# A change to a kernel

A Trainium2 kernel in Tile for eight cores. Each change is traced through the code before it is run; then its result is given, and at the end why.

## The inputs

From the reference program:

~~~python
kernel_name = 'mk_xattn_ffn_d1_seqx_r4_a4951e'
~~~

The reference program's inputs, by name, type and shape, before any split over the cores:

~~~text
x: bfloat16 [32, 112, 512]
ctx_512: bfloat16 [32, 375, 128]
L0_xattn_Wq: bfloat16 [512, 512]
L0_xattn_Wkv_expand: bfloat16 [1024, 128]
L0_xattn_Wout: bfloat16 [512, 512]
L0_ffn_gate_w: bfloat16 [8, 512]
L0_ffn_expert_fc1: bfloat16 [8, 352, 512]
L0_ffn_expert_fc2: bfloat16 [8, 352, 512]
L0_ffn_expert_proj: bfloat16 [8, 512, 352]
L0_ffn_shared_fc1: bfloat16 [1408, 512]
L0_ffn_shared_fc2: bfloat16 [1408, 512]
L0_ffn_shared_proj: bfloat16 [512, 1408]
L0_ffn_shared_gate_w: bfloat16 [1, 512]
~~~

## The kernel

This version passes the check below.

~~~python
import contextlib
import concourse.bass as bass
from concourse import mybir
from concourse.libnrt import PhysicalAddress, get_dma_mask_from_physical, logical_to_physical_core_id
BF = mybir.dt.bfloat16
F32 = mybir.dt.float32
U32 = mybir.dt.uint32
ACT = mybir.ActivationFunctionType
ALU = mybir.AluOpType
AX = mybir.AxisListType
CAP = 160
FULL = 448
NB = 4
S = 112
D8 = ("core_a", "core_b", "hbm")
def input_shard_spec():
    return {
        "x": (D8, None, None),
        "ctx_512": (D8, None, None),
        "L0_ffn_expert_fc1": (D8, None, None),
        "L0_ffn_expert_fc2": (D8, None, None),
        "L0_ffn_expert_proj": (None, D8, None),
        "L0_ffn_shared_fc1": (D8, None),
        "L0_ffn_shared_fc2": (D8, None),
        "L0_ffn_shared_proj": (D8, None),
    }
def kernel(tc, ins, outs):
    nc = tc.nc
    x, ctx = ins["x"], ins["ctx_512"]
    Wq, Wkv, Wout = ins["L0_xattn_Wq"], ins["L0_xattn_Wkv_expand"], ins["L0_xattn_Wout"]
    gw, sgw = ins["L0_ffn_gate_w"], ins["L0_ffn_shared_gate_w"]
    ef1, ef2, ep = ins["L0_ffn_expert_fc1"], ins["L0_ffn_expert_fc2"], ins["L0_ffn_expert_proj"]
    sf1, sf2, sp = ins["L0_ffn_shared_fc1"], ins["L0_ffn_shared_fc2"], ins["L0_ffn_shared_proj"]
    out = outs[0]
    xs_d = nc.dram_tensor("xs_d", [8 * FULL, 512], BF)
    o_d = nc.dram_tensor("o_d", [8 * FULL, 512], BF)
    cnt = [0]
    def evac(o, i):
        cnt[0] += 1
        if cnt[0] % 2:
            nc.scalar.copy(o, i)
        else:
            nc.vector.tensor_copy(o, i)
    with (
        tc.sbuf_pool(name="const", bufs=1) as cp,
        tc.sbuf_pool(name="wts", bufs=1) as wp,
        tc.psum_pool(name="ps", bufs=8) as pp,
        contextlib.ExitStack() as stack,
    ):
        def mmtile(shape, dt=F32):
            return pp.tile(shape, dt, name="mm", tag="mm", bufs=8)
        evA = wp.tile([128, 8, 2, 4, 176], BF, name="evA")
        evB = wp.tile([128, 8, 2, 4, 352], BF, name="evB")
        evC = wp.tile([128, 8, 4, 3, 2, 64], BF, name="evC")
        evD = wp.tile([128, 8, 11, 64], BF, name="evD")
        evL = wp.tile([128, 2, 4, 3, 128], BF, name="evL")
        ident = cp.tile([128, 128], BF, name="ident")
        ones = cp.tile([128, 128], BF, name="ones")
        triu = cp.tile([S, S], BF, name="triu")
        iota8 = cp.tile([S, 8], F32, name="iota8")
        iotaE = cp.tile([S, 8], F32, name="iotaE")
        xsb = cp.tile([S, NB, 512], BF, name="xsb")
        gwT = cp.tile([128, 4, 9], BF, name="gwT")
        oh = cp.tile([S, NB, 2, 8], F32, name="oh")
        msel = cp.tile([S, NB, 8], BF, name="msel")
        top = cp.tile([S, NB, 8], F32, name="top")
        tix = cp.tile([S, NB, 8], U32, name="tix")
        tixf = cp.tile([S, NB, 2], F32, name="tixf")
        lg = cp.tile([S, NB, 9], F32, name="lg")
        pos = cp.tile([S, NB, 8], F32, name="pos")
        jk = cp.tile([S, NB, 2, 8], F32, name="jk")
        slf = cp.tile([S, NB, 2], F32, name="slf")
        exw = cp.tile([S, NB, 8], F32, name="exw")
        es = cp.tile([S, NB, 1], F32, name="es")
        wts = cp.tile([S, NB, 2], F32, name="wts")
        sig = cp.tile([S, NB, 1], F32, name="sig")
        slot = cp.tile([S, NB, 2], U32, name="slot")
        halfc = cp.tile([S, 2], F32, name="halfc")
        nc.vector.memset(halfc[:], -0.5)
        def rstd_of(stat_in, n, pool, tag, bufs=1):
            st = pool.tile([S, n, 6], F32, name="st" + tag, bufs=bufs)
            mv = pool.tile([S, n, 2], F32, name="mv" + tag, bufs=bufs)
            rs = pool.tile([S, n, 1], F32, name="rs" + tag, bufs=bufs)
            for i in range(n):
                nc.vector.bn_stats(st[:, i, :], stat_in[i])
                nc.vector.bn_aggr(mv[:, i, :], st[:, i, :])
            nc.gpsimd.tensor_scalar_add(rs[:], mv[:, :, 1:2], 1e-5)
            nc.gpsimd.tensor_tensor(rs[:, :, 0], rs[:, :, 0], halfc[:, 0:n], ALU.pow)
            return mv, rs
        if True:
            stack2 = stack.enter_context(contextlib.ExitStack())
            ap = stack2.enter_context(tc.sbuf_pool(name="attn", bufs=1))
            ctxT = ap.tile([128, FULL], BF, name="ctxT")
            wkT = ap.tile([128, 1024], BF, name="wkT")
            woT = ap.tile([128, 4, 512], BF, name="woT")
            qT = ap.tile([128, 4, FULL], BF, name="qT")
            kT = ap.tile([128, 4, FULL], BF, name="kT")
            vv = ap.tile([S, NB, 16, 33], BF, name="vv")
            E = ap.tile([128, 16, S], BF, name="E")
            mask4 = ap.tile([S, 1, S], BF, name="mask4")
            Mt = [ap.tile([S, 128], BF, name="Mt%d" % b) for b in range(NB)]
            mp = stack.enter_context(tc.sbuf_pool(name="mid", bufs=1, side="right", reuse_waits="tile"))
            wq2 = mp.tile([128, 2, 4, 512], BF, name="wq2", tag="tx")
            xnT = mp.tile([128, 4, FULL], BF, name="xnT", tag="txn")
            rawB = mp.tile([88, 2, 4, 512], BF, name="rawB", tag="ths", padded_shape=[128, 2, 4, 616])
            wor = mp.tile([128, 4, 512], BF, name="wor", tag="two")
            sp_ = stack2.enter_context(tc.sbuf_pool(name="start", bufs=1))
            stack.enter_context(tc.manual_schedule())
            def raw(shape, name):
                return sp_.tile(shape, BF, name=name)
            wqr, wqT = wq2[:, 0], wq2[:, 1]
            ctxr = raw([S, NB, 128], "ctxr")
            wkr = raw([128, 8, 128], "wkr")
            xns = [sp_.tile([S, 512], BF, name="xn", tag="xn", bufs=4) for b in range(NB)]
            rawA = raw([88, 2, 2, 512], "rawA")
            mnA = raw([128, 2, 4, 176], "mnA")
            gr = sp_.tile([S, 512], BF, name="gr", tag="xn", bufs=4)
            rawC = raw([128, 4, 352], "rawC")
            rawD = raw([128, 4, 128], "rawD")
            rawE = raw([64, 8, 48], "rawE")
            rawF = raw([64, 3, 8, 16], "rawF")
            mnB = raw([128, 2, 4, 352], "mnB")
            mnC = raw([128, 4, 3, 2, 64], "mnC")
            mnD = raw([128, 11, 64], "mnD")
            xv = x[:, :, :].rearrange("b p c -> p b c")
            wqv = Wq[:, :].rearrange("(k p) c -> p k c", p=128)
            nc.sync.dma_start(out=xsb[:, 0:2], in_=xv[:, 0:2])
            nc.scalar.dma_start(out=wkr[:], in_=Wkv[:, :].rearrange("(k p) c -> p k c", p=128))
            nc.sync.dma_start(out=ctxr[:], in_=ctx[:, 0:S, :].rearrange("b p c -> p b c"))
            nc.scalar.dma_start(out=wqr[:, :, 0:256], in_=wqv[:, :, 0:256])
            nc.sync.dma_start(out=xsb[:, 2:4], in_=xv[:, 2:4])
            nc.scalar.dma_start(out=wqr[:, :, 256:512], in_=wqv[:, :, 256:512])
            nc.sync.dma_start(out=rawA[:, 0], in_=sf1[:, :].rearrange("(k p) c -> p k c", p=88))
            nc.sync.dma_start(out=rawA[:, 1], in_=sf2[:, :].rearrange("(k p) c -> p k c", p=88))
            for f, wsrc in enumerate((ef1, ef2)):
                nc.sync.dma_start(out=rawB[:, f], in_=wsrc[0, :, :].rearrange("(k p) c -> p k c", p=88))
            nc.sync.dma_start(out=wor[:], in_=Wout[:, :].rearrange("(k p) c -> p k c", p=128))
            for e2 in range(2):
                nc.sync.dma_start(out=rawC[64 * e2:64 * e2 + 64],
                                  in_=ep[:, :, :].rearrange("(a t) c f -> t c a f", t=2)[e2])
            spv = sp[:, :].rearrange("c (r f) -> c r f", r=8)
            nc.sync.dma_start(out=rawD[0:64], in_=spv[:, 0:4, 0:128])
            nc.sync.dma_start(out=rawD[64:128], in_=spv[:, 4:8, 0:128])
            nc.sync.dma_start(out=rawE[:], in_=spv[:, :, 128:176])
            nc.sync.dma_start(out=gr[0:8, :], in_=gw[:, :])
            nc.sync.dma_start(out=gr[8:9, :], in_=sgw[:, :])
            nc.vector.memset(ones[:], 1.0)
            nc.gpsimd.affine_select(out=ident[:], in_=ones[:], pattern=[[-1, 128]], compare_op=ALU.is_equal,
                                    fill=0.0, base=0, channel_multiplier=1)
            wt = mmtile([128, 512])
            for _ in range(32):
                nc.tensor.matmul(wt[:, 0:128], ones[:], ones[:], start=True, stop=True)
            nc.vector.memset(mnD[:], 0.0)
            nc.vector.memset(mask4[:], 0.0)
            nc.vector.memset(E[:], 0.0)
            nc.vector.memset(vv[:, :, :, 32:33], 1.0)
            nc.gpsimd.affine_select(out=mask4[:], in_=mask4[:], pattern=[[0, 1], [-1, S]], compare_op=ALU.is_ge,
                                    fill=-1e30, base=0, channel_multiplier=1)
            cc_block = contextlib.ExitStack()
            cc = cc_block.enter_context(tc.collective(replica_groups=[list(range(8))],
                                                      shared_outs=[evA[:], evB[:], evC[:], evD[:]], sems=4))
            def send(i, ev, o, m):
                cc.remote_dma_broadcast_einops(o, m, remote_sem=cc.sems[i], repeat="R p f -> S p R f")
                cc.wait_inc(cc.sems[i], 16, acquire=[ev[:]])
            for p in range(2):
                mv, rs = rstd_of([xsb[:, 2 * p, :], xsb[:, 2 * p + 1, :]], 2, sp_, "1_%d" % p)
                for i in range(2):
                    b = 2 * p + i
                    nc.vector.tensor_scalar(xns[b][:], xsb[:, b, :], mv[:, i, 0:1], rs[:, i, :], ALU.subtract, ALU.mult)
            for b in range(NB):
                nc.gpsimd.tensor_copy(Mt[b][:, 0:S], mask4[:, 0, :])
            nc.gpsimd.affine_select(out=E[:], in_=E[:], pattern=[[0, 16], [-1, S]], compare_op=ALU.not_equal,
                                    fill=1.0, base=0, channel_multiplier=1)
            nc.gpsimd.affine_select(out=E[:], in_=E[:], pattern=[[-1, 16], [0, S]], compare_op=ALU.not_equal,
                                    fill=1.0, base=-S, channel_multiplier=1)
            def tr_half(src, dst, h, copy):
                t = mmtile([128, 1024], BF)
                for c2 in range(2):
                    cc_ = h * 2 + c2
                    for k in range(4):
                        o = c2 * 512 + k * 128
                        nc.tensor.transpose(t[:, o:o + 128], src[:, k, cc_ * 128:cc_ * 128 + 128], ident[:])
                copy(dst[:, 2 * h:2 * h + 2, :].rearrange("p a b -> p (a b)"), t[:])
            t = mmtile([128, 1024], BF)
            for k in range(8):
                nc.tensor.transpose(t[:, k * 128:k * 128 + 128], wkr[:, k, :], ident[:])
            nc.scalar.copy(wkT[:], t[:])
            t = mmtile([128, 1024], BF)
            for b in range(NB):
                nc.tensor.transpose(t[:, b * S:b * S + S], ctxr[:, b, :], ident[0:S, 0:S])
            nc.scalar.copy(ctxT[:], t[:, 0:448])
            tr_half(wqr, wqT, 0, nc.scalar.copy)
            tr_half(wqr, wqT, 1, nc.scalar.copy)
            for g in range(4):
                t = mmtile([128, 512])
                nc.tensor.matmul(t[:, 0:448], wkT[:, g * 128:g * 128 + 128], ctxT[:], start=True, stop=True)
                nc.vector.tensor_copy(kT[:, g, :], t[:, 0:448])
            def xn_t(b):
                t = mmtile([128, 1024], BF)
                for c in range(4):
                    nc.tensor.transpose(t[:, c * S:c * S + S], xns[b][:, c * 128:c * 128 + 128], ident[0:S, 0:S])
                nc.scalar.copy(xnT[:, :, b * S:(b + 1) * S], t[:, 0:448].rearrange("p (a q) -> p a q", a=4))
            xn_t(0)
            xn_t(1)
            for f in range(2):
                t = mmtile([128, 1024], BF)
                for c in range(4):
                    for k in range(2):
                        o = c * 176 + k * 88
                        nc.tensor.transpose(t[:, o:o + 88], rawA[:, f, k, c * 128:c * 128 + 128], ident[0:88, 0:88])
                (nc.vector.tensor_copy if f else nc.scalar.copy)(mnA[:, f].rearrange("p a b -> p (a b)"), t[:, 0:704])
            send(0, evA, evA[:].rearrange("p r a b c -> p r (a b c)"), mnA[:].rearrange("p a b c -> p (a b c)"))
            xn_t(2)
            xn_t(3)
            for g in range(4):
                t = mmtile([128, 512])
                for c in range(4):
                    nc.tensor.matmul(t[:, 0:448], wqT[:, c, g * 128:g * 128 + 128], xnT[:, c, :], start=c == 0, stop=c == 3)
                nc.scalar.mul(qT[:, g, :], t[:, 0:448], 1.0 / (32.0 ** 0.5))
            def fill_v(b):
                t = mmtile([S, 512])
                nc.tensor.matmul(t[:], ctxT[:, b * S:b * S + S], wkT[:, 512:1024], start=True, stop=True)
                nc.scalar.copy(vv[:, b, :, 0:32], t[:].rearrange("p (h d) -> p h d", h=16))
            nc.gpsimd.affine_select(out=triu[:], in_=ones[0:S, 0:S], pattern=[[1, S]], compare_op=ALU.is_gt,
                                    fill=0.0, base=0, channel_multiplier=-1)
            nc.gpsimd.iota(iota8[:], [[1, 8]], base=0, channel_multiplier=0, allow_small_or_imprecise_dtypes=True)
            nc.gpsimd.iota(iotaE[:], [[FULL, 8]], base=0, channel_multiplier=0, allow_small_or_imprecise_dtypes=True)
            nc.gpsimd.tensor_copy(rawF[:].rearrange("p l r i -> p r l i"), rawE[:].rearrange("p r (l i) -> p r l i", l=3))
            for k in range(2):
                nc.sync.dma_start(
                    out=xs_d[:, :].rearrange("(e r) c -> e r c", e=8)[:, 80 * k:80 * k + 80, :].rearrange("e p c -> p e c"),
                    in_=mnD[0:80].rearrange("p a b -> p (a b)")[:, 0:512].rearrange("p (o c) -> p o c", o=1).to_broadcast([80, 8, 512]))
            def fill_b(f, h):
                def go():
                    t = mmtile([128, 1024], BF)
                    for c2 in range(2):
                        c = h * 2 + c2
                        for k in range(4):
                            o = c2 * 352 + k * 88
                            nc.tensor.transpose(t[:, o:o + 88], rawB[:, f, k, c * 128:c * 128 + 128], ident[0:88, 0:88])
                    nc.scalar.copy(mnB[:, f, 2 * h:2 * h + 2, :].rearrange("p a b -> p (a b)"), t[:, 0:704])
                    if f == 1 and h == 1:
                        send(1, evB, evB[:].rearrange("p r a b c -> p r (a b c)"), mnB[:].rearrange("p a b c -> p (a b c)"))
                return go
            def fill_c(h):
                def go():
                    t = mmtile([128, 1024], BF)
                    for a2_ in range(2):
                        a = h * 2 + a2_
                        for ch in range(3):
                            o = a2_ * 384 + ch * 128
                            b0 = (0, 128, 224)[ch]
                            nc.tensor.transpose(t[:, o:o + 128], rawC[:, a, b0:b0 + 128], ident[:])
                    nc.vector.tensor_copy(mnC[:, 2 * h:2 * h + 2].rearrange("p a b c d -> p (a b c d)"), t[:, 0:768])
                    nc.vector.memset(mnC[0:32, 2 * h:2 * h + 2, 2, :, :], 0.0)
                    if h == 1:
                        send(2, evC, evC[:].rearrange("p r a b c d -> p r (a b c d)"), mnC[:].rearrange("p a b c d -> p (a b c d)"))
                return go
            def fill_d():
                t = mmtile([128, 1024], BF)
                for j in range(4):
                    nc.tensor.transpose(t[:, j * 128:j * 128 + 128], rawD[:, j, :], ident[:])
                for l in range(3):
                    nc.tensor.transpose(t[:, 512 + l * 64:576 + l * 64], rawF[:, l].rearrange("p r i -> p (r i)"), ident[0:64, 0:64])
                tv = t[:, 0:512].rearrange("p (j h c) -> p j h c", j=4, h=2)
                nc.scalar.copy(mnD[:, 0:4, :], tv[:, :, 0, :])
                nc.scalar.copy(mnD[:, 4:8, :], tv[:, :, 1, :])
                nc.scalar.copy(mnD[:, 8:11, :], t[:, 512:704].rearrange("p (l c) -> p l c", l=3))
                send(3, evD, evD[:].rearrange("p r a b -> p r (a b)"), mnD[:].rearrange("p a b -> p (a b)"))
            def fill_g():
                t = mmtile([128, 1024], BF)
                for c in range(4):
                    nc.tensor.transpose(t[:, c * 16:c * 16 + 9], gr[0:9, c * 128:c * 128 + 128], ident[0:9, 0:9])
                nc.scalar.copy(gwT[:], t[:, 0:64].rearrange("p (c n) -> p c n", c=4)[:, :, 0:9])
            fills = [fill_b(0, 0), fill_b(0, 1), fill_b(1, 0), fill_b(1, 1),
                     lambda: tr_half(wor, woT, 0, nc.scalar.copy), lambda: tr_half(wor, woT, 1, nc.vector.tensor_copy),
                     fill_c(0), fill_c(1), fill_d, fill_g]
            def fill():
                if fills:
                    fills.pop(0)()
            a2 = stack2.enter_context(tc.sbuf_pool(name="att2", bufs=2))
            MTs, PTs, AOs, AOTs, nrm = {}, {}, {}, {}, {}
            def toks(b):
                return slice(b * S, (b + 1) * S)
            def st_a(b):
                for t2 in range(2):
                    sps = [mmtile([S, 512]) for jj in range(2)]
                    for jj in range(2):
                        nc.tensor.matmul(sps[jj][:, 0:448], ident[0:S, 0:S], mask4[:].to_broadcast([S, 4, S]),
                                         start=True, stop=False, skip_group_check=True)
                    for g in range(4):
                        for jj in range(2):
                            r = slice(32 * (2 * t2 + jj), 32 * (2 * t2 + jj) + 32)
                            nc.tensor.matmul(sps[jj][:, g * S:g * S + S], qT[r, g, toks(b)], kT[r, g, toks(b)],
                                             start=False, stop=g == 3, skip_group_check=True)
                    for jj in range(2):
                        c0 = S + 8 * t2 + 4 * jj
                        nc.vector.tensor_reduce(
                            out=Mt[b][:, c0:c0 + 4],
                            in_=sps[jj][:, 0:448].rearrange("p (g k) -> p g k", g=4),
                            axis=AX.X, op=ALU.max, negate=True)
            def st_bt(b):
                t = mmtile([128, 1024], BF)
                nc.tensor.transpose(t[:, 0:S], Mt[b][:], ident[0:S, 0:S])
                MTs[b] = a2.tile([128, S], BF, name="MT", bufs=3)
                nc.scalar.copy(MTs[b][:], t[:, 0:S])
            def st_be(b):
                PT = PTs[b] = a2.tile([S, 16, S], BF, name="PT", bufs=3)
                for t2 in range(2):
                    sps = [mmtile([S, 512]) for jj in range(2)]
                    for jj in range(2):
                        for g in range(4):
                            h = (2 * t2 + jj) * 4 + g
                            nc.tensor.matmul(sps[jj][:, g * S:g * S + S], E[:, h, :], MTs[b][:],
                                             start=g == 0, stop=False, skip_group_check=True)
                    for g in range(4):
                        for jj in range(2):
                            r = slice(32 * (2 * t2 + jj), 32 * (2 * t2 + jj) + 32)
                            nc.tensor.matmul(sps[jj][:, g * S:g * S + S], kT[r, g, toks(b)], qT[r, g, toks(b)],
                                             start=False, stop=g == 3, skip_group_check=True)
                    for jj in range(2):
                        j = 2 * t2 + jj
                        nc.scalar.activation(PT[:, 4 * j:4 * j + 4, :].rearrange("p g q -> p (g q)"),
                                             sps[jj][:, 0:448], ACT.Exp)
            def st_c(b):
                AO = AOs[b] = a2.tile([S, 16, 32], BF, name="AO", bufs=3)
                for hf in range(2):
                    t = mmtile([S, 512])
                    tv = t[:, 0:264].rearrange("p (h d) -> p h d", h=8)
                    for h8 in range(8):
                        h = hf * 8 + h8
                        hp = (h % 4) * 4 + h // 4
                        nc.tensor.matmul(tv[:, h8, :], PTs[b][:, hp, :], vv[:, b, h, :], start=True, stop=True,
                                         skip_group_check=True)
                    rc = a2.tile([S, 8, 1], F32, name="rc")
                    nc.vector.reciprocal(rc[:], tv[:, :, 32:33])
                    nc.vector.tensor_tensor(AO[:, hf * 8:hf * 8 + 8, :], tv[:, :, 0:32], rc[:].to_broadcast([S, 8, 32]), ALU.mult)
            def st_dt(b):
                t = mmtile([128, 1024], BF)
                for g in range(4):
                    nc.tensor.transpose(t[:, g * S:g * S + S], AOs[b][:, 4 * g:4 * g + 4, :], ident[0:S, 0:S])
                AOTs[b] = a2.tile([128, 4, S], BF, name="AOT")
                nc.scalar.copy(AOTs[b][:], t[:, 0:448].rearrange("p (a q) -> p a q", a=4))
            def st_dw(b):
                t = mmtile([S, 512])
                for g in range(4):
                    nc.tensor.matmul(t[:], AOTs[b][:, g, :], woT[:, g, :], start=g == 0, stop=g == 3)
                nc.vector.tensor_tensor(x2[:, b, :], t[:], xsb[:, b, :], ALU.add)
                mv, rs = rstd_of([x2[:, b, :]], 1, a2, "2_%d" % b, 1)
                nrm[b] = (mv, rs)
            def st_dn(b):
                mv, rs = nrm[b]
                nc.vector.tensor_scalar(xn2s[b], x2[:, b, :], mv[:, 0, 0:1], rs[:, 0, :], ALU.subtract, ALU.mult)
            def st_et(b):
                t = mmtile([128, 1024], BF)
                for c in range(4):
                    nc.tensor.transpose(t[:, c * S:c * S + S], xn2s[b][:, c * 128:c * 128 + 128], ident[0:S, 0:S])
                nc.scalar.copy(xn2T[:, :, toks(b)], t[:, 0:448].rearrange("p (a q) -> p a q", a=4))
            def st_er(b):
                t = mmtile([S, 512])
                for c in range(4):
                    nc.tensor.matmul(t[:, 0:9], xn2T[:, c, toks(b)], gwT[:, c, :], start=c == 0, stop=c == 3)
                nc.vector.tensor_copy(lg[:, b, :], t[:, 0:9])
                nc.vector.max(top[:, b, :], lg[:, b, 0:8])
                nc.vector.max_index(tix[:, b, :], top[:, b, :], lg[:, b, 0:8])
            scat = []
            def route_a(p):
                bs = slice(2 * p, 2 * p + 2)
                nc.vector.tensor_copy(tixf[:, bs, :], tix[:, bs, 0:2])
                for k in range(2):
                    nc.vector.tensor_tensor(oh[:, bs, k, :], tixf[:, bs, k:k + 1].to_broadcast([S, 2, 8]),
                                            iota8[:].rearrange("p (o e) -> p o e", o=1).to_broadcast([S, 2, 8]), ALU.is_equal)
                nc.vector.tensor_tensor(msel[:, bs, :], oh[:, bs, 0, :], oh[:, bs, 1, :], ALU.add)
            def route_b(p):
                bs = slice(2 * p, 2 * p + 2)
                t = mmtile([S, 512])
                for i in range(2):
                    b = 2 * p + i
                    for bb in range(b + 1):
                        nc.tensor.matmul(t[:, 8 * i:8 * i + 8], triu[:] if bb == b else ones[0:S, 0:S], msel[:, bb, :],
                                         start=bb == 0, stop=bb == b, skip_group_check=True)
                nc.vector.tensor_tensor(pos[:, bs, :], t[:, 0:16].rearrange("p (b e) -> p b e", b=2),
                                        iotaE[:].rearrange("p (o e) -> p o e", o=1).to_broadcast([S, 2, 8]), ALU.add)
                for k in range(2):
                    nc.vector.tensor_tensor(jk[:, bs, k, :], oh[:, bs, k, :], pos[:, bs, :], ALU.mult)
                nc.vector.tensor_reduce(out=slf[:, bs, :], in_=jk[:, bs], axis=AX.X, op=ALU.add)
                nc.vector.tensor_copy(slot[:, bs, :], slf[:, bs, :])
                for b in (2 * p, 2 * p + 1):
                    for k in range(2):
                        ins_ = nc.gpsimd.indirect_dma_start(out=xs_d[:, :], out_offset=bass.IndirectOffsetOnAxis(ap=slot[:, b, k:k + 1], axis=0),
                                                            in_=xn2s[b], in_offset=None)
                        ins_ = getattr(ins_, "ins", ins_)
                        for o_ in scat:
                            tc.declare_no_dep(ins_, o_, reason="the scatters write distinct rows")
                        scat.append(ins_)
            def left_fc():
                for f in range(2):
                    for c in range(4):
                        nc.gpsimd.tensor_copy(evL[:, f, c].rearrange("p l (r i) -> p r l i", r=8),
                                              evA[:, :, f, c, 128:176].rearrange("p r (l i) -> p r l i", l=3))
            def shared_fc(pool, j, th):
                n = th.stop - th.start
                ts = [mmtile([128, 512]) for f in range(2)]
                for f in range(2):
                    for c in range(4):
                        nc.tensor.matmul(ts[f][:, 0:n], evA[:, j, f, c, 0:128] if j < 8 else evL[:, f, c, j - 8, :], xn2T[:, c, th],
                                         start=c == 0, stop=c == 3)
                sl = pool.tile([128, 224], BF, name="sl", bufs=2)
                nc.scalar.activation(sl[:, 0:n], ts[0][:, 0:n], ACT.Silu)
                nc.vector.tensor_tensor(hs[:, j, th], ts[1][:, 0:n], sl[:, 0:n], ALU.mult)
            ALLT, H0, H1 = slice(0, 448), slice(0, 224), slice(224, 448)
            def S0(n=1):
                for _ in range(n):
                    shared_fc(a2, *sh.pop(0))
            sh = [(j, H0) for j in range(11)] + [(j, H1) for j in range(11)]
            st_a(0); fill(); fill_v(0); st_a(1); fill(); st_bt(0); fill_v(1); fill(); st_a(2); st_be(0); fill_v(2); st_bt(1); fill(); st_a(3); st_be(1)
            st_c(0); fill(); fill_v(3); st_bt(2); st_dt(0); fill(); fill()
            x2 = mp.tile([S, NB, 512], F32, name="x2", tag="tx")
            xn2T = mp.tile([128, 4, FULL], BF, name="xn2T", tag="txn")
            hs = mp.tile([128, 11, FULL], BF, name="hs", tag="ths")
            xn2a = mp.tile([128, 4, 512], BF, name="xn2a", tag="two")
            xn2s = [xn2a[0:S, b, :] for b in range(NB)]
            st_be(2); st_dw(0); left_fc(); fill(); st_bt(3); st_c(1); st_dt(1); fill(); st_dn(0); st_be(3); st_dw(1); st_et(0); fill(); st_c(2); st_dt(2); st_dn(1); st_dw(2); st_et(1); st_er(0); st_c(3); st_dt(3)
            st_dn(2); st_dw(3); st_er(1)
            route_a(0)
            while fills:
                fill()
            cc_block.close()
            S0(); st_dn(3); S0(); route_b(0); st_et(2); S0(); st_er(2); st_et(3); S0(); st_er(3); route_a(1); S0(2); route_b(1)
            S0(12)
            stack2.close()
            fp = stack.enter_context(tc.sbuf_pool(name="ffn", bufs=2, reuse_waits="tile"))
            xs_v = xs_d[:, :].rearrange("(e r) c -> e r c", e=8)
            o_v = o_d[:, :].rearrange("(e r) c -> e r c", e=8)
            xg = [fp.tile([128, 4, 512], BF, name="xg%d" % i, bufs=1) for i in range(2)]
            xl = [fp.tile([128, 512], BF, name="xl%d" % i, bufs=1) for i in range(2)]
            for i in range(2):
                nc.sync.dma_start(out=xg[i][:], in_=xs_v[4 * i:4 * i + 4, 0:128, :].rearrange("e p c -> p e c"))
                for e in range(4):
                    (nc.sync if e % 2 else nc.scalar).dma_start(out=xl[i][32 * e:32 * e + 32, :], in_=xs_v[4 * i + e, 128:CAP, :])
            xlTs, xes, hes = {}, {}, {}
            def ex_l(i):
                xlTs[i] = fp.tile([128, 4, 128], BF, name="xlT")
                t = mmtile([128, 1024], BF)
                for c in range(4):
                    nc.tensor.transpose(t[:, c * 128:c * 128 + 128], xl[i][:, c * 128:c * 128 + 128], ident[:])
                nc.vector.tensor_copy(xlTs[i][:].rearrange("p a b -> p (a b)"), t[:, 0:512])
            def ex_x(e):
                t = mmtile([128, 1024], BF)
                for c in range(4):
                    nc.tensor.transpose(t[:, c * 128:c * 128 + 128], xg[e // 4][:, e % 4, c * 128:c * 128 + 128], ident[:])
                xe = xes[e] = fp.tile([128, 4, CAP], BF, name="xe", bufs=3)
                nc.vector.tensor_copy(xe[:, :, 0:128], t[:, 0:512].rearrange("p (a b) -> p a b", a=4))
                nc.gpsimd.tensor_copy(xe[:, :, 128:CAP], xlTs[e // 4][:, :, 32 * (e % 4):32 * (e % 4) + 32])
            def ex_f(e):
                ts = [mmtile([128, 512]) for f in range(2)]
                for f in range(2):
                    for ch in range(3):
                        b0 = (0, 128, 224)[ch]
                        for c in range(4):
                            nc.tensor.matmul(ts[f][:, ch * CAP:ch * CAP + CAP], evB[:, e, f, c, b0:b0 + 128], xes[e][:, c, :],
                                             start=c == 0, stop=c == 3, skip_group_check=True)
                sl = fp.tile([128, 3 * CAP], BF, name="sle")
                he = hes[e] = fp.tile([128, 3, CAP], BF, name="he", bufs=8)
                nc.scalar.activation(sl[:], ts[0][:, 0:3 * CAP], ACT.Silu)
                nc.vector.tensor_tensor(he[:].rearrange("p a b -> p (a b)"), ts[1][:, 0:3 * CAP], sl[:], ALU.mult)
            def ex_g(e):
                t = mmtile([128, 512])
                for ch in range(3):
                    nc.tensor.matmul(t[:], hes[e][:, ch, 0:128], evC[:, :, e // 2, ch, e % 2, :], start=ch == 0, stop=ch == 2)
                og = fp.tile([128, 512], BF, name="og", bufs=6)
                nc.scalar.copy(og[:], t[:])
                nc.sync.dma_start(out=o_d[e * FULL:e * FULL + 128, :], in_=og[:])
            def ex_gl(i):
                t = mmtile([128, 512])
                for ch in range(3):
                    for e4 in range(4):
                        e = 4 * i + e4
                        nc.tensor.matmul(t[32 * e4:32 * e4 + 32, :], hes[e][:, ch, 128:CAP], evC[:, :, e // 2, ch, e % 2, :],
                                         start=ch == 0, stop=ch == 2, skip_group_check=True)
                og = fp.tile([128, 512], BF, name="ogl")
                nc.vector.tensor_copy(og[:], t[:])
                for e4 in range(4):
                    (nc.sync if e4 % 2 else nc.scalar).dma_start(out=o_v[4 * i + e4, 128:CAP, :], in_=og[32 * e4:32 * e4 + 32, :])
            ex_l(0); ex_x(0); ex_x(1); ex_f(0); ex_x(2); ex_f(1); ex_g(0); ex_x(3); ex_f(2); ex_g(1)
            ex_l(1); ex_x(4); ex_f(3); ex_g(2); ex_x(5); ex_f(4); ex_g(3); ex_gl(0)
            ex_x(6); ex_f(5); ex_g(4); ex_x(7); ex_f(6); ex_g(5); ex_f(7); ex_g(6); ex_g(7); ex_gl(1)
            nc.vector.tensor_tensor(exw[:], top[:], top[:, :, 0:1].to_broadcast([S, NB, 8]), ALU.subtract)
            nc.scalar.activation(sig[:], lg[:, :, 8:9], ACT.Tanh, scale=0.5)
            nc.vector.tensor_scalar(sig[:], sig[:], 0.5, 0.5, ALU.mult, ALU.add)
            for j, th in sh:
                shared_fc(fp, j, th)
            nc.scalar.activation(exw[:], exw[:], ACT.Exp)
            nc.vector.tensor_reduce(out=es[:], in_=exw[:], axis=AX.X, op=ALU.add)
            nc.vector.reciprocal(es[:], es[:])
            nc.vector.tensor_tensor(wts[:], exw[:, :, 0:2], es[:].to_broadcast([S, NB, 2]), ALU.mult)
            evBf = evB[:].rearrange("p r a b c -> p (r a b c)")
            evO = [evBf[0:S, b * 4096:(b + 1) * 4096].rearrange("p (r c) -> p r c", r=8) for b in range(NB)]
            yo = fp.tile([S, NB, 512], BF, name="yo", bufs=1)
            ov = out[:, :, :].rearrange("(r b) p c -> b p r c", b=NB)
            with tc.collective(replica_groups=[list(range(8))], shared_outs=[evB[:]], sems=NB) as cc:
                gts = [[fp.tile([S, 512], BF, name="gt%d" % k, bufs=4) for k in range(2)] for b in range(NB)]
                for b in range(NB):
                    for k in range(2):
                        nc.gpsimd.indirect_dma_start(out=gts[b][k][:], out_offset=None, in_=o_d[:, :],
                                                     in_offset=bass.IndirectOffsetOnAxis(ap=slot[:, b, k:k + 1], axis=0))
                for b in range(NB):
                    t = mmtile([S, 512])
                    for j in range(11):
                        nc.tensor.matmul(t[:], hs[:, j, toks(b)], evD[:, :, j, :], start=j == 0, stop=j == 10)
                    nc.vector.scalar_tensor_tensor(x2[:, b, :], gts[b][0][:], wts[:, b, 0:1], x2[:, b, :], ALU.mult, ALU.add)
                    nc.vector.scalar_tensor_tensor(x2[:, b, :], gts[b][1][:], wts[:, b, 1:2], x2[:, b, :], ALU.mult, ALU.add)
                    nc.vector.scalar_tensor_tensor(yo[:, b, :], t[:], sig[:, b, :], x2[:, b, :], ALU.mult, ALU.add)
                for arm in tc.SwitchCoreId([mybir.EngineType.Pool, mybir.EngineType.SP], n=128):
                    rank = arm.logical % 8
                    phys = [logical_to_physical_core_id(arm.logical - rank + r, 0) for r in range(8)]
                    masks = [get_dma_mask_from_physical(phys[r], phys[0]) for r in range(8)]
                    if rank == 0:
                        cc.wait_entry_barrier(synchronizes=[evB[:]])
                        for b in range(NB):
                            nc.sync.dma_start(out=ov[b][:, 0, :], in_=yo[:, b, :])
                            cc.wait_inc(cc.sems[b], sum(m.bit_count() for m in masks[1:]), acquire=[evO[b]])
                            nc.sync.dma_start(out=ov[b][:, 1:8, :], in_=evO[b][:, 1:8, :])
                    else:
                        pa = PhysicalAddress.from_phys(phys[0], node_id=arm.node_id_4)
                        for b in range(NB):
                            cc.remote_dma(evO[b][:, rank, :], yo[:, b, :], remote_sem=cc.sems[b], pid=pa.pnc,
                                          routing_id=pa.rid, dma_engine_mask=masks[rank])
~~~

## The check

Each version is built for the chip and then run in the instruction-level simulator with its race detector on. The run must end, and the outputs must be finite and agree with the reference within bounds. A version can fail by a data race, a semaphore race, a deadlock, NaN or inf, wrong values, a read of memory that it has not written, or a refusal by the build. The simulator fills memory that was never written with NaN and refuses most reads of bytes that still belong to an earlier tile. Tile gives a tile its slot at its first write; tiles of one tag take their slots in the order in which the code first writes them, while other ready work may be reordered; a deadlock over slots is found when the kernel is built.

## Change 1, to the kernel above

~~~diff
--- before.py
+++ after.py
@@ -274,7 +274,7 @@
                 nc.scalar.copy(gwT[:], t[:, 0:64].rearrange("p (c n) -> p c n", c=4)[:, :, 0:9])
             fills = [fill_b(0, 0), fill_b(0, 1), fill_b(1, 0), fill_b(1, 1),
                      lambda: tr_half(wor, woT, 0, nc.scalar.copy), lambda: tr_half(wor, woT, 1, nc.vector.tensor_copy),
-                     fill_c(0), fill_c(1), fill_d, fill_g]
+                     fill_c(0), fill_c(1), fill_g, fill_d]
             def fill():
                 if fills:
                     fills.pop(0)()
@@ -413,20 +413,18 @@
                 for _ in range(n):
                     shared_fc(a2, *sh.pop(0))
             sh = [(j, H0) for j in range(11)] + [(j, H1) for j in range(11)]
-            st_a(0); fill(); fill_v(0); st_a(1); fill(); st_bt(0); fill_v(1); fill(); st_a(2); st_be(0); fill_v(2); st_bt(1); fill(); st_a(3); st_be(1)
-            st_c(0); fill(); fill_v(3); st_bt(2); st_dt(0); fill(); fill()
+            st_a(0); fill(); fill_v(0); st_a(1); fill(); st_bt(0); fill(); fill_v(1); st_a(2); st_be(0); st_bt(1); fill_v(2); fill(); left_fc(); st_a(3); st_be(1)
+            st_c(0); st_bt(2); fill(); fill_v(3); st_be(2); st_dt(0); st_c(1); fill(); st_bt(3)
             x2 = mp.tile([S, NB, 512], F32, name="x2", tag="tx")
             xn2T = mp.tile([128, 4, FULL], BF, name="xn2T", tag="txn")
             hs = mp.tile([128, 11, FULL], BF, name="hs", tag="ths")
             xn2a = mp.tile([128, 4, 512], BF, name="xn2a", tag="two")
             xn2s = [xn2a[0:S, b, :] for b in range(NB)]
-            st_be(2); st_dw(0); left_fc(); fill(); st_bt(3); st_c(1); st_dt(1); fill(); st_dn(0); st_be(3); st_dw(1); st_et(0); fill(); st_c(2); st_dt(2); st_dn(1); st_dw(2); st_et(1); st_er(0); st_c(3); st_dt(3)
-            st_dn(2); st_dw(3); st_er(1)
-            route_a(0)
+            st_dw(0); st_dt(1); st_be(3); st_dn(0); st_dw(1); st_c(2); fill(); fill(); fill(); st_et(0); st_dt(2); st_dn(1); st_c(3); st_er(0); st_et(1); st_dw(2)
             while fills:
                 fill()
             cc_block.close()
-            S0(); st_dn(3); S0(); route_b(0); st_et(2); S0(); st_er(2); st_et(3); S0(); st_er(3); route_a(1); S0(2); route_b(1)
+            st_dt(3); st_dn(2); S0(); st_er(1); route_a(0); st_dw(3); S0(); route_b(0); st_dn(3); S0(); st_et(2); S0(); st_er(2); st_et(3); S0(); st_er(3); route_a(1); S0(2); route_b(1)
             S0(12)
             stack2.close()
             fp = stack.enter_context(tc.sbuf_pool(name="ffn", bufs=2, reuse_waits="tile"))
~~~

### Trace

1. The hunks in order.
 - `fills` swaps its last two entries: `fill_g` (PSUM tag `mm`, `gr`, `gwT`) now comes before `fill_d` (`rawD`, `rawF`, `mnD`, semaphore 3, `evD`).
 - The two attention lines are reordered. `left_fc()` (`evA` to `evL`) moves up, `st_be(2)`, `st_c(1)` and `st_bt(3)` move above the `mp` tiles, and one fill leaves this stretch.
 - The line after `xn2s` is reordered. `st_dt(3)`, `st_dn(2)`, `st_er(1)`, `route_a(0)` and `st_dw(3)` move past `cc_block.close()`, and one more `S0()` appears.
 - No shape, tag, buffer count or semaphore number changes.

2. Fill counts. Line one calls `fill()` four times: B(0,0), B(0,1), B(1,0), B(1,1). The fourth carries `send(1, ...)`. Line two calls it twice, for both `wor` halves. The third line calls it three times in a row: C(0), C(1) with `send(2, ...)`, then `fill_g`. `while fills` runs `fill_d` with `send(3, ...)`. All ten run, and the four sends keep the order 0, 1, 2, 3 before `cc_block.close()`.

3. Does any reader come before its fill? `st_dw(0)` reads `woT[:, g, :]`; both halves are written by fills five and six. `st_er(0)` reads `gwT`; `fill_g` is the ninth fill, before `st_et(0)` and `st_er(0)`. Without the swap the ninth would be `fill_d` and `gwT` would be unwritten, so the swap is needed and is present. `fill_v(0..3)` precede `st_c(0..3)`; `fill_v(3)` sits before `st_c(1)` and `st_c(3)`.

4. Stage chains per b. b=0: a, bt, be, c, dt, dw, dn, et, er. b=1: `st_dt(1)` follows `st_c(1)`, `st_dw(1)` follows it, then `st_dn(1)`, `st_et(1)`, and `st_er(1)` after the close. b=2: `st_bt(2)`, `st_be(2)`, `st_c(2)`, `st_dt(2)`, `st_dw(2)`, `st_dn(2)`, `st_et(2)`, `st_er(2)`. b=3: `st_bt(3)`, `st_be(3)`, `st_c(3)`, `st_dt(3)`, `st_dw(3)`, `st_dn(3)`, `st_et(3)`, `st_er(3)`. Every dictionary key exists before its use, and `x2` is named before the first `st_dw`.

5. Rotating slots.
 - MT, three: `MTs[3]` is written at `st_bt(3)`; `MTs[0]` was last read in `st_be(0)`.
 - PT, three: `PTs[3]` in `st_be(3)`; `PTs[0]` ended in `st_c(0)`.
 - AO, three: `AOs[3]` in `st_c(3)`; `AOs[0]` ended in `st_dt(0)`.
 - AOT, two: dt0, dw0, dt1, dw1, dt2, dw2, dt3, dw3. The third needs dw0 and the fourth dw1, both earlier.
 - PSUM `mm`: each stage evacuates its own tiles within its own lines, so a waiter always waits on earlier code. No slot cycle appears.

6. The `mp` successors. `x2` follows `wq2`, last read by the qT matmuls. `xn2T` follows `xnT`, read by the same matmuls. `hs` follows `rawB`, last read by fill four. `xn2a` follows `wor`, last read by fill six, and is first written in `st_dn(0)`. All last readers come earlier in the code.

7. Could the earlier `left_fc()` read `evA` before the peers' data, or block GpSimd in a cycle across cores? `send(0, ...)` ran before the attention lines, with `cc.wait_inc(cc.sems[i], 16, acquire=[ev[:]])`, which ties later `evA` readers to the arrival. Every core issues send 0, and also send 1, ahead of its own `left_fc()`, so no peer's broadcast waits behind that copy. Operands are SBUF on both sides, legal for GpSimd. `evL` is first read by `shared_fc` with j≥8, later.

8. S0 counts. Before `S0(12)` the calls are 1+1+1+1+1+2 = 7, so j=0..6 on H0. H0 needs `xn2T` columns 0:224, written by `st_et(0)` and `st_et(1)` before the first `S0()`. The next twelve are entries 7 to 18. Entry 11 begins H1, after `st_et(2)` and `st_et(3)`. Three remain for `for j, th in sh`, making 22; `hs` is complete.

9. Routing. `route_a(0)` follows `st_er(0)` and `st_er(1)`; `route_b(0)` follows it and reads `msel` 0 and 1. `route_b(0)` now scatters before `st_dn(3)`, which writes `xn2a` column block 3, while the scatters read blocks 0 and 1. The second pair comes after `st_er(3)`. The zero fill of `xs_d` still precedes, and `declare_no_dep` covers scatters only.

10. `fill_d` writes `mnD` after the zero-fill DMA has been traced, so the tracked write-after-read order stands. What `cc_block.close()` emits is not printed. The stages moved past it touch no `ev` tile except through `S0`, which came after it already.

11. No fault was met. The riskiest access is the earlier `evA` read in `left_fc()`, closed by the `wait_inc` with `acquire=[ev[:]]` in `send(0, ...)`; next is `gwT` in `st_er(0)`, closed by `fill_g` as ninth fill. The forecast is that the version passes.

Verdict before the run: it passes the check (chance of passing: 90 in 100).

### Result

The version passed the check.

## Why change 1 passed

A near version read memory that it had not written, or went out of bounds:

~~~text
concourse.bass_interp.WorkerFailure: Worker process crashed during simulation: 1 (exit code 1), 2 (exit code 1), 3 (exit code 1), 4 (exit code 1), 8 (exit code 1)
Worker 1 raised RuntimeError: Attempt to read data for sbuf tensor gwT_114 (id: 17) accessed memory that's uninitialized
(The other workers' errors are in this exception's `raised`, and on stderr.)
~~~

From that version to this one:

~~~diff
--- before.py
+++ after.py
@@ -275,5 +275,5 @@
             fills = [fill_b(0, 0), fill_b(0, 1), fill_b(1, 0), fill_b(1, 1),
                      lambda: tr_half(wor, woT, 0, nc.scalar.copy), lambda: tr_half(wor, woT, 1, nc.vector.tensor_copy),
-                     fill_c(0), fill_c(1), fill_d, fill_g]
+                     fill_c(0), fill_c(1), fill_g, fill_d]
             def fill():
                 if fills:
@@ -421,5 +421,5 @@
             xn2a = mp.tile([128, 4, 512], BF, name="xn2a", tag="two")
             xn2s = [xn2a[0:S, b, :] for b in range(NB)]
-            st_dw(0); st_dt(1); st_be(3); st_dn(0); st_dw(1); st_c(2); fill(); fill(); st_et(0); st_dt(2); st_dn(1); st_c(3); st_er(0); st_et(1); st_dw(2)
+            st_dw(0); st_dt(1); st_be(3); st_dn(0); st_dw(1); st_c(2); fill(); fill(); fill(); st_et(0); st_dt(2); st_dn(1); st_c(3); st_er(0); st_et(1); st_dw(2)
             while fills:
                 fill()
~~~

The place most easily broken is `st_er(0)`, whose matmul reads `gwT[:, c, :]`. The only writer of `gwT` is `fill_g`, run whenever the queue reaches it. So the rule, from the code and confirmed by the message, is that enough `fill()` calls must come before `st_er(0)` in program order; Tile can order a read only behind a write already traced.

In this version the first attention line makes four calls and the second two. The next line makes `fill(); fill(); fill();` ahead of `st_er(0)`. That is nine, and with `fill_c(0), fill_c(1), fill_g, fill_d` the ninth entry is `fill_g`.

The near version had two calls there and `fill_d, fill_g` at the end. Eight calls stopped at `fill_c(1)`, so `fill_g` ran only in `while fills`, after `st_er(0)`. Its message names `gwT_114` as uninitialized. The message names no instruction, but only `st_er` reads `gwT`, and `st_er(0)` is its one call ahead of `while fills`. By count each edit alone is too little: a third call with the old order runs `fill_d`, and the swap with two calls still ends at `fill_c(1)`. Neither half was run.

The starting kernel made ten calls (4 + 3 + 3) before `st_er(0)`, so `fill_g` as tenth entry was in time.

On a chip. No chip run of this version is shown, and a pass in the simulator leaves that open.

The trace in hindsight. Step 3 decided it, using the count of step 2: 4 + 2 + 3 = 9, with `fill_g` ninth, ahead of `st_er(0)`. It also saw that "Without the swap the ninth would be `fill_d`", which the count confirms. No step that the verdict rests on is found false. In step 7, "no peer's broadcast waits behind that copy" is shown only for sends 0 and 1: sends 2 and 3 come after `left_fc()` in the code. No cycle follows, since its copies need only send 0. Step 8 recounts right: 7 + 12 + 3 = 22. Step 10 rested on the unprinted work of `cc_block.close()` and said so; the pass settles that the stages moved past it are accepted by this check. The pass also settles, in the simulator, the earlier `left_fc()` of step 7: `send(0, ...)` had declared its count with `acquire=[ev[:]]`, which makes later `evA` reads wait for it. The declaration itself executes nothing and holds no engine; the wait falls on the GpSimd copies in `left_fc()`, which need only send 0.

To carry over. When stages are reordered around a queue of deferred writers such as `fills`, count the pops before each reader and name the entry each pop runs; both the number of pops and the order of the list must put the writer ahead.
